# Order of the tensor engine's prologue in the two feed-forward phases: first hidden products against the first gate transpose

A Trainium2 kernel in raw Bass, reviewed for correctness before it was run.

## The reference

~~~python
import numpy as np
import jax
import jax.numpy as jnp
def _softmax(x, axis=-1):
    return jax.nn.softmax(x, axis=axis)
def _gelu(x):
    return jax.nn.gelu(x, approximate=True)
def _silu(x):
    return jax.nn.silu(x)
def _sigmoid(x):
    return jax.nn.sigmoid(x)
def _layernorm(x, axis=-1, eps=1e-05):
    m = jnp.mean(x, axis=axis, keepdims=True)
    v = jnp.var(x, axis=axis, keepdims=True)
    return (x - m) / jnp.sqrt(v + eps)
def _scatter_add(tgt, idx, src, axis=0):
    return tgt.at[idx].add(src)
def _segment_sum(src, seg, n):
    return jax.ops.segment_sum(src, seg, n)
kernel_name = 'mk_flamingo_gated_d2_seqx_r8_79eb75'
def setup_inputs(seed: int=0):
    np.random.seed(seed)
    _w = jnp.asarray
    def _rec_inputs():
        import jax
        import jax.numpy as jnp
        _rk = jax.random.key(seed)
        x = 0.0003765 + 1 * jax.random.normal(jax.random.fold_in(_rk, 1), (16, 128, 256), jnp.float32)
        _lenS = 128 - jax.random.randint(jax.random.fold_in(_rk, 7), (16,), 0, max(1, 128 // 4) + 1, jnp.int32)
        _lenS2 = 128 - jax.random.randint(jax.random.fold_in(_rk, 8), (16,), 0, max(1, 128 // 4) + 1, jnp.int32)
        _ctx_2048P = jax.random.normal(jax.random.fold_in(_rk, 11), (16, 16, 256), jnp.float32)
        _ctx_2048c = jax.random.dirichlet(jax.random.fold_in(_rk, 511), 0.3 * jnp.ones((16,), jnp.float32), (16, 128))
        _ctx_2048t = jnp.einsum('bsk,bkd->bsd', _ctx_2048c, _ctx_2048P)
        _ctx_2048t = _ctx_2048t * jax.lax.rsqrt(jnp.mean(jnp.square(_ctx_2048t)) + 1e-12) * 0.953939
        ctx_2048 = -0.000292821 + 1.00034 * (_ctx_2048t + 0.3 * jax.random.normal(jax.random.fold_in(_rk, 611), (16, 128, 256), jnp.float32))
        _g = jax.random.normal(jax.random.fold_in(_rk, 9001), (2, 2), jnp.float32)
        _g = jnp.sign(_g) * jnp.maximum(jnp.abs(_g), 1.0) + (_g == 0) * 1.0
        g_xattn = _g[0]
        g_ffn = _g[1]
        return (x, ctx_2048, g_xattn, g_ffn)
    x, ctx_2048, g_xattn, g_ffn = _rec_inputs()
    def _L0_xattn_setup():
        import jax, jax.numpy as jnp
        import numpy as np
        key = jax.random.key(seed)
        k1, k2, k3, k4, k5 = jax.random.split(key, 5)
        B, D_MODEL, L = (2, 128, 256)
        HEAD_DIM = 8
        H = D_MODEL // HEAD_DIM
        return {'k': jax.random.normal(k1, (B, D_MODEL, L), dtype=jnp.float32), 'v': jax.random.normal(k2, (B, D_MODEL, L), dtype=jnp.float32), 'q': jax.random.normal(k3, (B, D_MODEL, L), dtype=jnp.float32), 'ssm_kernel': jax.random.normal(k4, (H, L), dtype=jnp.float32), 'D': jax.random.normal(k5, (H,), dtype=jnp.float32), 'head_dim': HEAD_DIM}
    _L0_xattn_all = _L0_xattn_setup()
    _L0_xattn_in = {k: v for k, v in _L0_xattn_all.items() if k in ('ssm_kernel', 'D')}
    del _L0_xattn_all
    def _L0_ffn_setup():
        import jax, jax.numpy as jnp
        import numpy as np
        B, S, D = (2, 256, 256)
        E = 8
        TOPK = 2
        H_SHARED = 1024
        H_ROUTED = 128
        STD = 0.02
        key = jax.random.key(seed)
        ks = jax.random.split(key, 7)
        return {'x': jax.random.normal(ks[0], (B, S, D), jnp.float32), 'w12': jax.random.normal(ks[1], (E, 2 * H_ROUTED, D), jnp.float32) * STD, 'w3': jax.random.normal(ks[2], (E, D, H_ROUTED), jnp.float32) * STD, 'router_w': jax.random.normal(ks[3], (E, D), jnp.float32) * STD, 'expert_bias': jnp.zeros((E,), jnp.float32), 'sw1': jax.random.normal(ks[4], (H_SHARED, D), jnp.float32) * STD, 'sw2': jax.random.normal(ks[5], (H_SHARED, D), jnp.float32) * STD, 'sw3': jax.random.normal(ks[6], (D, H_SHARED), jnp.float32) * STD}
    _L0_ffn_all = _L0_ffn_setup()
    _L0_ffn_in = {k: v for k, v in _L0_ffn_all.items() if k in ('w12', 'w3', 'router_w', 'expert_bias', 'sw1', 'sw2', 'sw3')}
    del _L0_ffn_all
    def _L1_xattn_setup():
        import jax, jax.numpy as jnp
        import numpy as np
        HIDDEN = 256
        NUM_HEADS = 16
        HEAD_DIM = HIDDEN // NUM_HEADS
        CHUNK = 128
        SCALE = HEAD_DIM ** (-0.5)
        def _chunked_causal_attention(q, k, v):
            B, H, S, D = q.shape
            n_chunks = S // CHUNK
            kc = k.reshape(B, H, n_chunks, CHUNK, D).transpose(2, 0, 1, 3, 4)
            vc = v.reshape(B, H, n_chunks, CHUNK, D).transpose(2, 0, 1, 3, 4)
            j0s = jnp.arange(n_chunks) * CHUNK
            q_idx = jnp.arange(S)[:, None]
            k_off = jnp.arange(CHUNK)[None, :]
            out0 = jnp.zeros_like(q)
            m0 = jnp.full((B, H, S, 1), -jnp.inf, dtype=q.dtype)
            s0 = jnp.zeros((B, H, S, 1), dtype=q.dtype)
            def step(carry, inputs):
                out, m, s = carry
                kj, vj, j0 = inputs
                scores = jnp.einsum('bhqd,bhkd->bhqk', q, kj) * SCALE
                causal = j0 + k_off > q_idx
                scores = jnp.where(causal[None, None], -jnp.inf, scores)
                chunk_max = scores.max(axis=-1, keepdims=True)
                new_m = jnp.maximum(m, chunk_max)
                exp_old = jnp.exp(m - new_m)
                exp_c = jnp.exp(scores - new_m)
                new_s = s * exp_old + exp_c.sum(axis=-1, keepdims=True)
                out = out * (s / new_s) * exp_old + jnp.einsum('bhqk,bhkd->bhqd', exp_c / new_s, vj)
                return ((out, new_m, new_s), None)
            (out, _, _), _ = jax.lax.scan(step, (out0, m0, s0), (kc, vc, j0s))
            return out
        key = jax.random.key(seed)
        kq, kk, kv = jax.random.split(key, 3)
        B, S = (2, 512)
        return {'query': jax.random.normal(kq, (B, S, HIDDEN), dtype=jnp.float32), 'key': jax.random.normal(kk, (B, S, HIDDEN), dtype=jnp.float32), 'value': jax.random.normal(kv, (B, S, HIDDEN), dtype=jnp.float32)}
    _L1_xattn_all = _L1_xattn_setup()
    _L1_xattn_in = {k: v for k, v in _L1_xattn_all.items() if k in ()}
    del _L1_xattn_all
    def _L1_ffn_setup():
        import jax, jax.numpy as jnp
        import numpy as np
        D = 256
        M = 128
        E = 32
        K = 6
        G = 8
        KG = 4
        SH = 256
        SCALE = 2.5
        def _route(xf, Wr, br):
            T = xf.shape[0]
            s = jax.nn.sigmoid(xf @ Wr.T + br)
            sg = s.reshape(T, G, E // G)
            group_w = jax.lax.top_k(sg, 2)[0].sum(-1)
            top_g = jax.lax.top_k(group_w, KG)[1]
            gmask = jnp.zeros((T, G), bool).at[jnp.arange(T)[:, None], top_g].set(True)
            masked = jnp.where(gmask[:, :, None], sg, 0.0).reshape(T, E)
            idx = jax.lax.top_k(masked, K)[1]
            w = jnp.take_along_axis(s, idx, axis=1)
            w = w / (w.sum(-1, keepdims=True) + 1e-20)
            return (idx, w * SCALE)
        key = jax.random.key(seed)
        ks = jax.random.split(key, 7)
        w = 0.02
        return {'hidden_tensor': jax.random.normal(ks[0], (2, 256, D), dtype=jnp.float32), 'Wr': jax.random.normal(ks[1], (E, D), dtype=jnp.float32) * w, 'br': jax.random.normal(ks[2], (E,), dtype=jnp.float32) * w, 'W1': jax.random.normal(ks[3], (E, M, D), dtype=jnp.float32) * w, 'W2': jax.random.normal(ks[4], (E, D, M), dtype=jnp.float32) * w, 'Ws1': jax.random.normal(ks[5], (SH, D), dtype=jnp.float32) * w, 'Ws2': jax.random.normal(ks[6], (D, SH), dtype=jnp.float32) * w}
    _L1_ffn_all = _L1_ffn_setup()
    _L1_ffn_in = {k: v for k, v in _L1_ffn_all.items() if k in ('Wr', 'br', 'W1', 'W2', 'Ws1', 'Ws2')}
    del _L1_ffn_all
    return {'x': x, 'ctx_2048': ctx_2048, 'g_xattn': g_xattn, 'g_ffn': g_ffn, 'L0_xattn_ssm_kernel': _L0_xattn_in['ssm_kernel'], 'L0_xattn_D': _L0_xattn_in['D'], 'L0_ffn_w12': _L0_ffn_in['w12'], 'L0_ffn_w3': _L0_ffn_in['w3'], 'L0_ffn_router_w': _L0_ffn_in['router_w'], 'L0_ffn_expert_bias': _L0_ffn_in['expert_bias'], 'L0_ffn_sw1': _L0_ffn_in['sw1'], 'L0_ffn_sw2': _L0_ffn_in['sw2'], 'L0_ffn_sw3': _L0_ffn_in['sw3'], 'L1_ffn_Wr': _L1_ffn_in['Wr'], 'L1_ffn_br': _L1_ffn_in['br'], 'L1_ffn_W1': _L1_ffn_in['W1'], 'L1_ffn_W2': _L1_ffn_in['W2'], 'L1_ffn_Ws1': _L1_ffn_in['Ws1'], 'L1_ffn_Ws2': _L1_ffn_in['Ws2']}
def reference(x, ctx_2048, g_xattn, g_ffn, L0_xattn_ssm_kernel, L0_xattn_D, L0_ffn_w12, L0_ffn_w3, L0_ffn_router_w, L0_ffn_expert_bias, L0_ffn_sw1, L0_ffn_sw2, L0_ffn_sw3, L1_ffn_Wr, L1_ffn_br, L1_ffn_W1, L1_ffn_W2, L1_ffn_Ws1, L1_ffn_Ws2):
    import jax
    import jax.numpy as jnp
    def _L0_xattn_ref(k, v, q, ssm_kernel, D, head_dim):
        import jax, jax.numpy as jnp
        import numpy as np
        B, HD, L = k.shape
        H = HD // head_dim
        fft_size = 2 * L
        k_ = k.reshape(B, H, head_dim, L)
        v_ = v.reshape(B, H, head_dim, L)
        q_ = q.reshape(B, H, head_dim, L)
        kv = jnp.einsum('bhil,bhjl->bijhl', k_, v_)
        kv_f = jnp.fft.rfft(kv, n=fft_size)
        kernel_f = jnp.fft.rfft(ssm_kernel, n=fft_size)
        y = jnp.fft.irfft(kv_f * kernel_f, n=fft_size)[..., :L]
        out = y + kv * D[None, None, None, :, None]
        out = jnp.einsum('bijhl,bhil->bjhl', out, q_)
        out = jnp.transpose(out, (0, 2, 1, 3)).reshape(B, H * head_dim, L)
        return out.astype(k.dtype)
    def _L0_ffn_ref(x, w12, w3, router_w, expert_bias, sw1, sw2, sw3):
        import jax, jax.numpy as jnp
        import numpy as np
        B, S, D = (2, 256, 256)
        E = 8
        TOPK = 2
        H_SHARED = 1024
        H_ROUTED = 128
        STD = 0.02
        b, s, d = x.shape
        g = x @ sw1.T
        u = x @ sw2.T
        shared_out = jax.nn.silu(g) * u @ sw3.T
        scores = jax.nn.sigmoid(x @ router_w.T)
        selection_scores = scores + expert_bias
        _, top_idx = jax.lax.top_k(selection_scores, TOPK)
        top_scores = jnp.take_along_axis(scores, top_idx, axis=-1)
        top_scores = top_scores / (top_scores.sum(-1, keepdims=True) + 1e-09)
        flat_x = x.reshape(-1, d)
        T = flat_x.shape[0]
        flat_idx = top_idx.reshape(T, TOPK)
        flat_sc = top_scores.reshape(T, TOPK)
        combine = jnp.zeros((T, E), x.dtype).at[jnp.arange(T)[:, None], flat_idx].add(flat_sc)
        h12 = jnp.einsum('td,ehd->teh', flat_x, w12)
        h1, h2 = jnp.split(h12, 2, axis=-1)
        h = jax.nn.silu(h1) * h2
        out_e = jnp.einsum('teh,edh->ted', h, w3)
        routed_out = jnp.einsum('ted,te->td', out_e, combine).reshape(b, s, d)
        return shared_out + routed_out
    def _L1_xattn_ref(query, key, value):
        import jax, jax.numpy as jnp
        import numpy as np
        HIDDEN = 256
        NUM_HEADS = 16
        HEAD_DIM = HIDDEN // NUM_HEADS
        CHUNK = 128
        SCALE = HEAD_DIM ** (-0.5)
        def _chunked_causal_attention(q, k, v):
            B, H, S, D = q.shape
            n_chunks = S // CHUNK
            kc = k.reshape(B, H, n_chunks, CHUNK, D).transpose(2, 0, 1, 3, 4)
            vc = v.reshape(B, H, n_chunks, CHUNK, D).transpose(2, 0, 1, 3, 4)
            j0s = jnp.arange(n_chunks) * CHUNK
            q_idx = jnp.arange(S)[:, None]
            k_off = jnp.arange(CHUNK)[None, :]
            out0 = jnp.zeros_like(q)
            m0 = jnp.full((B, H, S, 1), -jnp.inf, dtype=q.dtype)
            s0 = jnp.zeros((B, H, S, 1), dtype=q.dtype)
            def step(carry, inputs):
                out, m, s = carry
                kj, vj, j0 = inputs
                scores = jnp.einsum('bhqd,bhkd->bhqk', q, kj) * SCALE
                causal = j0 + k_off > q_idx
                scores = jnp.where(causal[None, None], -jnp.inf, scores)
                chunk_max = scores.max(axis=-1, keepdims=True)
                new_m = jnp.maximum(m, chunk_max)
                exp_old = jnp.exp(m - new_m)
                exp_c = jnp.exp(scores - new_m)
                new_s = s * exp_old + exp_c.sum(axis=-1, keepdims=True)
                out = out * (s / new_s) * exp_old + jnp.einsum('bhqk,bhkd->bhqd', exp_c / new_s, vj)
                return ((out, new_m, new_s), None)
            (out, _, _), _ = jax.lax.scan(step, (out0, m0, s0), (kc, vc, j0s))
            return out
        B, S, _ = query.shape
        q = query.reshape(B, S, NUM_HEADS, HEAD_DIM).transpose(0, 2, 1, 3)
        k = key.reshape(B, S, NUM_HEADS, HEAD_DIM).transpose(0, 2, 1, 3)
        v = value.reshape(B, S, NUM_HEADS, HEAD_DIM).transpose(0, 2, 1, 3)
        out = _chunked_causal_attention(q, k, v)
        return out.transpose(0, 2, 1, 3).reshape(B, S, HIDDEN)
    def _L1_ffn_ref(hidden_tensor, Wr, br, W1, W2, Ws1, Ws2):
        import jax, jax.numpy as jnp
        import numpy as np
        D = 256
        M = 128
        E = 32
        K = 6
        G = 8
        KG = 4
        SH = 256
        SCALE = 2.5
        def _route(xf, Wr, br):
            T = xf.shape[0]
            s = jax.nn.sigmoid(xf @ Wr.T + br)
            sg = s.reshape(T, G, E // G)
            group_w = jax.lax.top_k(sg, 2)[0].sum(-1)
            top_g = jax.lax.top_k(group_w, KG)[1]
            gmask = jnp.zeros((T, G), bool).at[jnp.arange(T)[:, None], top_g].set(True)
            masked = jnp.where(gmask[:, :, None], sg, 0.0).reshape(T, E)
            idx = jax.lax.top_k(masked, K)[1]
            w = jnp.take_along_axis(s, idx, axis=1)
            w = w / (w.sum(-1, keepdims=True) + 1e-20)
            return (idx, w * SCALE)
        B, Tlen, C = hidden_tensor.shape
        xf = hidden_tensor.reshape(-1, C).astype(jnp.float32)
        T = xf.shape[0]
        idx, w = _route(xf, Wr, br)
        gate = jnp.zeros((T, E), w.dtype).at[jnp.arange(T)[:, None], idx].add(w)
        def step(acc, ew):
            w1, w2, g = ew
            h = jnp.square(jax.nn.relu(xf @ w1.T)) @ w2.T
            return (acc + g[:, None] * h, None)
        acc, _ = jax.lax.scan(step, jnp.zeros_like(xf), (W1, W2, gate.T))
        moe_out = acc.reshape(B, Tlen, C).astype(hidden_tensor.dtype)
        shared = jnp.square(jax.nn.relu(hidden_tensor @ Ws1.T)) @ Ws2.T
        return shared + moe_out
    x = x + jnp.tanh(g_xattn[0]) * _L0_xattn_ref(ctx_2048, ctx_2048, _layernorm(x, axis=-1), L0_xattn_ssm_kernel, L0_xattn_D, 8)
    x = x + jnp.tanh(g_ffn[0]) * _L0_ffn_ref(_layernorm(x, axis=-1), L0_ffn_w12, L0_ffn_w3, L0_ffn_router_w, L0_ffn_expert_bias, L0_ffn_sw1, L0_ffn_sw2, L0_ffn_sw3)
    x = x + jnp.tanh(g_xattn[1]) * _L1_xattn_ref(_layernorm(x, axis=-1), ctx_2048, ctx_2048)
    x = x + jnp.tanh(g_ffn[1]) * _L1_ffn_ref(_layernorm(x, axis=-1), L1_ffn_Wr, L1_ffn_br, L1_ffn_W1, L1_ffn_W2, L1_ffn_Ws1, L1_ffn_Ws2)
    return x
_drawn_inputs = setup_inputs
def setup_inputs(seed=0):
    import zlib
    import numpy as np
    out = dict(_drawn_inputs(seed))
    spreads = {'g_ffn': (-1.0, 0.6), 'L0_ffn_expert_bias': (0.0, 0.8)}
    factors = {'L0_ffn_w12': 8.0,
     'L0_ffn_w3': 8.0,
     'L0_ffn_router_w': 8.0,
     'L0_ffn_sw1': 8.0,
     'L0_ffn_sw2': 8.0,
     'L0_ffn_sw3': 8.0,
     'L1_ffn_Wr': 8.0,
     'L1_ffn_br': 8.0,
     'L1_ffn_W1': 8.0,
     'L1_ffn_W2': 8.0,
     'L1_ffn_Ws1': 8.0,
     'L1_ffn_Ws2': 8.0}
    for name, (base, spread) in spreads.items():
        noise = np.random.default_rng([zlib.crc32(name.encode()), seed]).standard_normal(out[name].shape)
        drawn = base * np.exp(spread * noise) if base else spread * noise
        out[name] = jnp.asarray(drawn.astype(out[name].dtype))
    for name, factor in factors.items():
        out[name] = (out[name] * factor).astype(out[name].dtype)
    return out
~~~

## The kernel before

This version deadlocked:

~~~text
DeadlockException: Deadlock detected!
simulate(): machine quiescent with 43 timeline(s) still parked — deadlock:
  core 0 I-5953: parked on SemWait { wait: SyncWait { sync_type: semaphore, id: 221, ant_name: Some("f1_gates_t_copied"), wait_mode: sem_ge_imm, wait_value: Some(1), wait_reg: None }, receive_overhead_ns: 0 }
  core 0 I-6433: parked on SemWait { wait: SyncWait { sync_type: semaphore, id: 236, ant_name: Some("f1_t_done"), wait_mode: sem_ge_imm, wait_value: Some(5), wait_reg: None }, receive_overhead_ns: 35 }
  core 0 I-6435: parked on DeviceAcquire { device: Engine { engine: Pool, component: WAIT_STAGE }, role: OTHER, parts: DeviceParts { mask: 65535, mode: 0 } }
  core 0 I-6437: parked on DeviceAcquire { device: Engine { engine: Pool, component: WAIT_STAGE }, role: OTHER, parts: DeviceParts { mask: 65535, mode: 0 } }
  core 0 I-6439: parked on DeviceAcquire { device: Engine { engine: Pool, component: WAIT_STAGE }, role: OTHER, parts: DeviceParts { mask: 65535, mode: 0 } }
  core 0 I-6441: parked on DeviceAcquire { device: Engine { engine: Pool, component: WAIT_STAGE }, role: OTHER, parts: DeviceParts { mask: 65535, mode: 0 } }
  core 0 I-6633: parked on SemWait { wait: SyncWait { sync_type: semaphore, id: 220, ant_name: Some("f1_gates_t"), wait_mode: sem_ge_imm, wait_value: Some(1), wait_reg: None }, receive_overhead_ns: 8 }
[cut]
~~~

Parts that the change does not touch are left out, as marked.

~~~python
from contextlib import ExitStack
import concourse.bass as bass
from concourse import mybir
F32 = mybir.dt.float32
F32R = mybir.dt.float32r
BF16 = mybir.dt.bfloat16
ALU = mybir.AluOpType
ACT = mybir.ActivationFunctionType
AX_X = mybir.AxisListType.X
P = 128
NB = 16
D = 256
T = NB * P
NH0, HD0 = 16, 8
NH1, HD1 = 16, 16
E0, E1 = 8, 32
U0 = 1024 // P + E0
U1 = E1 + 256 // P
TOP0, TOP1, G1, KG1 = 2, 6, 8, 4
SCALE1 = HD1 ** -0.5
ROUTE_SCALE = 2.5
BLK = 512
NBLK = T // BLK
BPB = BLK // P
EPS = 1e-5
FILL = -1.0e30
TAKEN = -2.0e30
S = 4
# ... lines 29 to 37 left out
def build(nc, x, ctx_rev, ctx_rev_t, ctx_nat, ctx_nat_t, g_x, g_f, kpad, d_skip, wu0, rw0, eb0, wu1, rw1, br1,
          ident_c, anti_c, identb_c, rowmask_c, headmask_c, causal_c, out):
    top = ExitStack()
    with top:
        def sb(name, shape, dt=F32, ctx=top):
            return ctx.enter_context(nc.sbuf_tensor(name, shape, dt))
        def sem(name):
            return top.enter_context(nc.semaphore(name))
        bank = [top.enter_context(nc.psum_tensor(f"bank{i}", [P, 2, 512], F32)) for i in range(4)]
        def bk(i):
            return bank[i // 2][:, i % 2, :]
        X = sb("X", [P, NB, D])
# ... lines 50 to 56 left out
        gates0 = nc.dram_tensor("gates0", (U0, T), F32, kind="Internal").ap()
        gates1 = nc.dram_tensor("gates1", (U1, T), F32, kind="Internal").ap()
# ... lines 59 to 79 left out
        with pa:
            KR = sb("k_rows", [P, 2, 4, D], ctx=pa)
            KA = sb("k_signed_hi", [P, 2, 4, D], F32R, pa)
            K4 = sb("k_terms", [P, 2, 4, D], F32R, pa)
            cRT = sb("ctx_rev_t_sb", [P, 2, T], ctx=pa)
            TM = sb("toeplitz", [P, 4, 4, 384], ctx=pa)
# ... lines 86 to 89 left out
            KM = sb("k_masked", [P, 2, 4, 4, D], F32R, pa)
# ... lines 91 to 95 left out
            VP = sb("v_padded", [P, 2, 2, 4, P], ctx=pa)
            W = sb("w_decayed", [P, 4, 2, 384], ctx=pa)
# ... lines 98 to 120 left out
            NPAIR = NB * 8
# ... lines 122 to 370 left out
        def feed_forward(tag, E, U, gated, rw, rbias, wu, gates, tgcol, route, final):
            WC = 768 if gated else 512
            HB = 2 if gated else 4
            LA = 1 if gated else 2
            WA = 2 if gated else 1
            YL = 0 if gated else 1
            NU = NBLK * U
            pf = ExitStack()
            with pf:
# ... lines 380 to 412 left out
                G = sb(f"G{tag}", [P, S, BLK], F32, pf)
# ... lines 414 to 437 left out
                TAIL = (U // S - 1) * S
# ... lines 439 to 441 left out
                with nc.Block() as block:
# ... lines 443 to 585 left out
                        x_hi(0)
                        x_hi(1)
                        logits_t_copy(0)
                        for N in range(WA):
                            w_hi(N, N, 16)
                        logits_t_copy(1)
                        sigmoid(0)
                        gates_t_copy(0)
                        sigmoid(1)
                        walk(act, unit, between)
                        epilogue(NBLK - 1)
                    @block.vector
                    def _(dve):
                        dve.sem_inc(s_yd if gated else s_wo, S)
                        dve.sem_inc(s_td, S)
                        dve.sem_inc(s_xa, 2)
                        def w_lo(N, slot):
                            dve.wait_ge(s_wh, N + 1)
                            dve.tensor_tensor(wlo[:, slot, :], wraw[:, slot, :], whi[:, slot, :].bitcast(F32),
                                              ALU.subtract).then_inc(s_wo, 1)
                        def y_lo(N, slot):
                            dve.wait_ge(s_yh, N + 1)
                            dve.tensor_tensor(ylo[:, slot, :], y[:, slot, :], yhi[:, slot, :].bitcast(F32),
                                              ALU.subtract).then_inc(s_yl, 1)
                        def unit(blk, N, n, slot, landed):
                            if not gated and not (is_int(N) and N + WA >= NU):
                                w_lo(N + WA, (slot + WA) % S)
                            dve.wait_ge(s_ac, N + 1)
                            dve.wait_ge(s_yd, N + 1)
                            if gated:
                                dve.tensor_tensor(t[:, slot, :], bank[slot % HB][:, 1, :], r[:, slot, :], ALU.mult).then_inc(s_td, 1)
                                dve.wait_ge(s_gl[slot], landed)
                                dve.wait_ge(s_td, N + S + 1)
                                dve.tensor_tensor(y[:, slot, :], t[:, slot, :], G[:, slot, :], ALU.mult).then_inc(s_yd, 1)
                            else:
                                dve.wait_ge(s_gl[slot], landed)
                                dve.tensor_tensor(t[:, slot, :], r[:, slot, :], G[:, slot, :], ALU.mult).then_inc(s_td, 1)
                            if YL == 0:
                                y_lo(N, slot)
                            elif not (is_int(N) and N == 0):
                                y_lo(N - 1, (slot - 1) % S)
                        def epilogue(blk):
                            if YL == 1 and blk == NBLK - 1:
                                y_lo(NU - 1, (NU - 1) % S)
                            dve.wait_ge(s_ot, blk + 1)
                            for i in range(2):
                                xv = X[:, blk * BPB + 2 * i:blk * BPB + 2 * i + 2, :].rearrange("p b d -> p (b d)")
                                last = dve.tensor_tensor(xv, acc(blk)[:, i, :], xv, ALU.add)
                            last.then_inc(s_xa, 1)
                            if not final:
                                dve.wait_ge(s_xa, blk + 3)
                                for b in range(blk * BPB, (blk + 1) * BPB):
                                    dve.bn_stats(stats[:, b, :], X[:, b, :]).then_inc(s_xs, 1)
                        def normed(m):
                            if m > 1:
                                dve.wait_ge(s_t, m - 1)
                            for j in range(BPB):
                                b = m * BPB + j
                                last = dve.tensor_scalar(xn[:, m % 2, j, :], X[:, b, :], mv[:, b, 0:1], rstd[:, b:b + 1],
                                                         ALU.subtract, ALU.mult)
                            last.then_inc(s_n, 1)
                        def x_lo(m):
                            dve.wait_ge(s_h, m + 1)
                            for c in range(2):
                                tok = slice(m * BLK, (m + 1) * BLK)
                                last = dve.tensor_tensor(xl[:, c, tok], prep_banks(m)[c], xh[:, c, tok].bitcast(F32), ALU.subtract)
                            last.then_inc(s_l, 1)
                        def logits(m):
                            dve.wait_ge(s_lg, m + 1)
                            if m > 0:
                                dve.wait_ge(s_sg, m)
                            rt.logits(dve, prep_banks(m)[1][:, 0:BPB * E].rearrange("p (b e) -> p b e", e=E), s_lgc)
                        def gates_of(m):
                            dve.wait_ge(s_sg, m + 1)
                            if m > 0:
                                dve.wait_ge(s_gT, m)
                            rt.gates(dve, s_gt)
                        def between(blk, n):
                            if n == 0 and blk == 0:
                                gates_of(1)
                            if n == 2 and blk > 0:
                                epilogue(blk - 1)
                            if blk + 2 < NBLK:
                                if n == 1:
                                    normed(blk + 2)
                                if n == 3:
                                    x_lo(blk + 2)
                                if n == TAIL + 2:
                                    logits(blk + 2)
                                if n == TAIL + 3:
                                    gates_of(blk + 2)
                        variances(dve, s_ag, 0, s_v)
                        rt.constants(dve)
                        dve.wait_ge(s_rw, 1)
                        dve.tensor_tensor(rwl[:], rwf[:], rwh[:].bitcast(F32), ALU.subtract).then_inc(s_rw, 1)
                        dve.wait_ge(s_r, 1)
                        normed(0)
                        normed(1)
                        x_lo(0)
                        x_lo(1)
                        for N in range(0 if gated else WA):
                            w_lo(N, N)
                        logits(0)
                        gates_of(0)
                        logits(1)
                        walk(dve, unit, between)
                        epilogue(NBLK - 1)
                    @block.tensor
                    def _(pe):
                        pe.sem_inc(s_od, S)
                        def h_prod(blk, N, slot):
                            pe.wait_ge(s_wo, S + N + 1)
                            if gated:
                                pe.wait_ge(s_td, N + S - HB + 1)
                            else:
                                pe.wait_ge(s_ac, N - HB + 1) if not (is_int(N) and N < HB) else None
                            xs = slice(blk * BLK, (blk + 1) * BLK)
                            for a in range(2 if gated else 1):
                                o = bank[slot % HB][:, a, :] if gated else bk(slot % HB)
                                m = 0
                                for c in range(2):
                                    wc = slice(a * D + c * P, a * D + (c + 1) * P)
                                    for w_, x_ in ((whi, xh), (whi, xl), (wlo, xh)):
                                        last = pe.matmul(o, w_[:, slot, wc], x_[:, c, xs], start=(m == 0), stop=(m == 5))
                                        m += 1
                            last.then_inc(s_hd, 1)
                        def o_prod(blk, N, n, slot):
                            pe.wait_ge(s_yl, N + 1)
                            first = is_int(n) and n == 0
                            end = is_int(n) and n == U - 1
                            if first:
                                pe.wait_ge(s_xa, blk + 1)
                                pe.wait_ge(s_gc, (1, 3, 4, 4)[blk])
                            for c in range(2):
                                wc = slice(WC - D + c * P, WC - D + (c + 1) * P)
                                for m, (w_, y_) in enumerate(((whi, yhi), (whi, ylo), (wlo, yhi))):
                                    last = pe.matmul(acc(blk)[:, c, :], w_[:, slot, wc], y_[:, slot, :],
                                                     start=(first and m == 0), stop=(end and m == 2), skip_group_check=True)
                            last.then_inc(s_od, 1)
                        def unit(blk, N, n, slot, landed):
                            if not (is_int(N) and N + LA >= NU):
                                nxt = blk + 1 if is_int(n) and n + LA >= U else blk
                                h_prod(nxt, N + LA, (slot + LA) % S)
                            o_prod(blk, N, n, slot)
                        def epilogue(blk):
                            pe.wait_ge(s_os, blk + 1)
                            for j in range(BPB):
                                for c in range(2):
                                    last = pe.transpose(acc(blk)[:, j // 2, (j % 2) * D + c * P:(j % 2) * D + (c + 1) * P],
                                                        os_[:, c, j * P:(j + 1) * P], ident[:])
                            last.then_inc(s_ot, 1)
                        def transposed(m):
                            pe.wait_ge(s_n, m + 1)
                            if m == 2:
                                pe.wait_ge(s_gc, 2)
                            if m == 3:
                                pe.wait_ge(s_xa, 3)
                            for c in range(2):
                                for j in range(BPB):
                                    last = pe.transpose(prep_banks(m)[c][:, j * P:(j + 1) * P], xn[:, m % 2, j, c * P:(c + 1) * P], ident[:])
                            last.then_inc(s_t, 1)
                        def logits_t(m):
                            pe.wait_ge(s_l, m + 1)
                            tok = slice(m * BLK, (m + 1) * BLK)
                            i = 0
                            for c in range(2):
                                for w_, x_ in ((rwh, xh), (rwh, xl), (rwl, xh)):
                                    last = pe.matmul(prep_banks(m)[0][0:E, :], w_[:, c, :], x_[:, c, tok], start=(i == 0), stop=(i == 5))
                                    i += 1
                            last.then_inc(s_lt, 1)
                        def logits(m):
                            pe.wait_ge(s_lc, m + 1)
                            for j in range(BPB):
                                last = pe.transpose(prep_banks(m)[1][:, j * E:(j + 1) * E], lts[:, j * P:(j + 1) * P], ident[0:E, 0:E])
                            last.then_inc(s_lg, 1)
                        def gates_t(m):
                            pe.wait_ge(s_gt, m + 1)
                            for j in range(BPB):
                                last = pe.transpose(prep_banks(m)[0][0:U, j * P:(j + 1) * P], gt[:, j, :], ident[:])
                            last.then_inc(s_gT, 1)
                        def between(blk, n):
                            if n == 1 and blk > 0:
                                epilogue(blk - 1)
                            if n == 1 and blk == 0:
                                gates_t(1)
                            if blk + 2 < NBLK:
                                if n == 2:
                                    transposed(blk + 2)
                                if n == TAIL:
                                    logits_t(blk + 2)
                                if n == TAIL + 1:
                                    logits(blk + 2)
                                if n == TAIL + 3:
                                    gates_t(blk + 2)
                        pe.wait_ge(s_rw, 2)
                        for m in range(2):
                            transposed(m)
                        for m in range(2):
                            logits_t(m)
                            logits(m)
                        for N in range(LA):
                            h_prod(0, N, N)
                        gates_t(0)
                        walk(pe, unit, between)
                        epilogue(NBLK - 1)
        def top_k(dve, step, pd, rd, m8, n, k):
            for b in range(BPB):
                last = dve.max(m8[:, b, :], pd[:, b, 0:n])
            step(last)
            step(dve.memset(m8[:, :, k:8], FILL))
            for b in range(BPB):
                last = dve.match_replace(rd[:, b, :], m8[:, b, :], pd[:, b, :], TAKEN)
            step(last)
        class Route0:
            def __init__(self, ctx, lg, gt, bias, s_ro):
                self.lg, self.gt, self.bias, self.st = lg, gt, bias, Steps(s_ro)
                self.sc = sb("sc0", [P, BPB, E0], F32, ctx)
                self.pd = sb("pd0", [P, BPB, E0 + 6], F32, ctx)
                self.rd = sb("rd0", [P, BPB, E0 + 6], F32, ctx)
                self.m8 = sb("m80", [P, BPB, 8], F32, ctx)
                self.wt = sb("wt0", [P, BPB, E0], F32, ctx)
                self.sm = sb("sm0", [P, BPB], F32, ctx)
                self.rc = sb("rc0", [P, BPB], F32, ctx)
            def constants(self, dve):
                self.st.up(dve.memset(self.pd[:], FILL))
                self.st.up(dve.memset(self.gt[:], 1.0))
                dve.wait_ge(self.st.sem, self.st.n)
            def logits(self, dve, src, ready):
                dve.tensor_copy(self.lg[:], src).then_inc(ready, 1)
            def gates(self, dve, ready):
                def step(ins):
                    dve.wait_ge(self.st.sem, self.st.up(ins))
                step(dve.tensor_tensor(self.pd[:, :, 0:E0], self.sc[:], self.bias[:].unsqueeze(1).broadcast_to((P, BPB, E0)), ALU.add))
                top_k(dve, step, self.pd, self.rd, self.m8, E0, TOP0)
                step(dve.tensor_tensor(self.wt[:], self.rd[:, :, 0:E0], self.pd[:, :, 0:E0], ALU.not_equal))
                step(dve.tensor_tensor(self.wt[:], self.wt[:], self.sc[:], ALU.mult))
                step(dve.tensor_reduce(self.sm[:], self.wt[:], AX_X, ALU.add))
                step(dve.tensor_scalar(self.sm[:], self.sm[:], 1e-9, None, ALU.add))
                step(dve.reciprocal(self.rc[:], self.sm[:]))
                dve.tensor_tensor(self.gt[:, :, 0:E0], self.wt[:], self.rc[:].unsqueeze(2).broadcast_to((P, BPB, E0)),
                                  ALU.mult).then_inc(ready, 1)
        class Route1:
            def __init__(self, ctx, lg, gt, bias, s_ro):
                self.lg, self.gt, self.bias, self.st = lg, gt, bias, Steps(s_ro)
                self.sc = sb("sc1", [P, BPB, E1], F32, ctx)
                self.hi = [sb(f"hi1{i}", [P, BPB, G1], F32, ctx) for i in range(2)]
                self.lo = [sb(f"lo1{i}", [P, BPB, G1], F32, ctx) for i in range(2)]
                self.gd = sb("gd1", [P, BPB, G1 + 8 - KG1], F32, ctx)
                self.gr = sb("gr1", [P, BPB, G1 + 8 - KG1], F32, ctx)
                self.gm = sb("gm1", [P, BPB, G1], F32, ctx)
                self.pd = sb("pd1", [P, BPB, E1 + 8 - TOP1], F32, ctx)
                self.rd = sb("rd1", [P, BPB, E1 + 8 - TOP1], F32, ctx)
                self.m8 = sb("m81", [P, BPB, 8], F32, ctx)
                self.wt = sb("wt1", [P, BPB, E1], F32, ctx)
                self.sm = sb("sm1", [P, BPB], F32, ctx)
                self.rc = sb("rc1", [P, BPB], F32, ctx)
            def constants(self, dve):
                self.st.up(dve.memset(self.pd[:], FILL))
                self.st.up(dve.memset(self.gd[:], FILL))
                self.st.up(dve.memset(self.gt[:], 1.0))
                dve.wait_ge(self.st.sem, self.st.n)
            def logits(self, dve, src, ready):
                dve.tensor_tensor(self.lg[:], src, self.bias[:].unsqueeze(1).broadcast_to((P, BPB, E1)), ALU.add).then_inc(ready, 1)
            def gates(self, dve, ready):
                st = self.st
                def step(ins):
                    dve.wait_ge(st.sem, st.up(ins))
                q = self.sc[:].rearrange("p b (g k) -> p b g k", k=E1 // G1)
                for i in range(2):
                    a, c = q[:, :, :, 2 * i], q[:, :, :, 2 * i + 1]
                    st.up(dve.tensor_tensor(self.hi[i][:], a, c, ALU.max))
                    st.up(dve.tensor_tensor(self.lo[i][:], a, c, ALU.min))
                dve.wait_ge(st.sem, st.n)
                for i in range(2):
                    st.up(dve.tensor_tensor(self.lo[i][:], self.lo[i][:], self.hi[i][:], ALU.add))
                st.up(dve.tensor_tensor(self.gm[:], self.hi[0][:], self.hi[1][:], ALU.add))
                dve.wait_ge(st.sem, st.n)
                step(dve.tensor_tensor(self.lo[0][:], self.lo[0][:], self.lo[1][:], ALU.max))
                step(dve.tensor_tensor(self.gd[:, :, 0:G1], self.lo[0][:], self.gm[:], ALU.max))
                top_k(dve, step, self.gd, self.gr, self.m8, G1, KG1)
                step(dve.tensor_tensor(self.gm[:], self.gr[:, :, 0:G1], self.gd[:, :, 0:G1], ALU.not_equal))
                for k in range(E1 // G1):
                    last = dve.tensor_tensor(self.pd[:, :, 0:E1].rearrange("p b (g k) -> p b g k", k=E1 // G1)[:, :, :, k],
                                             q[:, :, :, k], self.gm[:], ALU.mult)
                step(last)
                top_k(dve, step, self.pd, self.rd, self.m8, E1, TOP1)
                step(dve.tensor_tensor(self.wt[:], self.rd[:, :, 0:E1], self.pd[:, :, 0:E1], ALU.not_equal))
                step(dve.tensor_tensor(self.wt[:], self.wt[:], self.sc[:], ALU.mult))
                step(dve.tensor_reduce(self.sm[:], self.wt[:], AX_X, ALU.add))
                step(dve.tensor_scalar(self.sm[:], self.sm[:], 1e-20, None, ALU.add))
                step(dve.reciprocal(self.rc[:], self.sm[:]))
                step(dve.tensor_tensor(self.wt[:], self.wt[:], self.rc[:].unsqueeze(2).broadcast_to((P, BPB, E1)), ALU.mult))
                dve.tensor_scalar(self.gt[:, :, 0:E1], self.wt[:], ROUTE_SCALE, None, ALU.mult).then_inc(ready, 1)
        feed_forward("f0", E0, U0, True, rw0, eb0, wu0, gates0, 2, Route0, False)
        pc = ExitStack()
        with pc:
            KT = sb("ctx_nat_t_sb", [P, 2, T], ctx=pc)
            headmask = sb("headmask", [P, 8], ctx=pc)
            causal = sb("causal", [P, 4, P], BF16, pc)
            identb = sb("identb", [P, P], BF16, pc)
            KP = sb("k_heads", [P, 2, 2, 8, P], ctx=pc)
            V = sb("v_slot", [P, 2, D + HD1], ctx=pc)
            xn = sb("xn_c", [P, 2, D], ctx=pc)
            rstdq = sb("rstd_scaled", [P, NB], ctx=pc)
            qT = sb("q_t", [P, 2, 2, P], ctx=pc)
            nmax = sb("neg_max", [P, 2, NH1], ctx=pc)
            Pr = sb("probs", [P, 8, P], ctx=pc)
            den = sb("den", [P, 2, NH1], ctx=pc)
            rden = sb("rden", [P, 2, NH1], ctx=pc)
            PT = sb("probs_t", [P, 2, 4, P], ctx=pc)
            oT = sb("o_t", [P, 4, P], ctx=pc)
            ov = sb("o_norm", [P, D], ctx=pc)
            s_v, s_r = rstd_part("c")
            s_ag = sem("c_moments")
            s_cl = [sem(f"c_k_loaded{i}") for i in range(2)]
            s_vl = [sem(f"c_v_loaded{i}") for i in range(2)]
            s_vz = sem("c_v_pad_zeroed")
            s_cc = sem("c_consts")
            s_kp = sem("c_k_ready")
            s_n = sem("c_normed")
            s_xt = sem("c_x_t")
            s_qt = sem("c_q_ready")
            s_s = sem("c_scores")
            s_m = sem("c_max")
            s_e = sem("c_exp")
            s_pt = sem("c_probs_t")
            s_pc = sem("c_probs_t_copied")
            s_pv = sem("c_quads_done")
            s_oe = sem("c_out_t_copied")
            s_ot = sem("c_out_ready")
            s_xd = sem("c_residual")
            s_sd = sem("c_dve_step")
            s_rq = sem("c_rstd_scaled")
            def batches(eng, batch):
                batch(0, 0, False, True)
                batch(1, 1, True, True)
                with eng.Fori(1, NB // 2 - 1) as i:
                    for u in range(2):
                        batch(i * 2 + u, u, True, True)
                batch(NB - 2, 0, True, True)
                batch(NB - 1, 1, True, False)
            with nc.Block() as block:
                @block.sync
                def _(sp):
                    sp.dma_start(headmask[:], headmask_c).then_inc(s_cc, 16)
                    sp.dma_start(causal[:], causal_c).then_inc(s_cc, 16)
                    sp.dma_start(identb[:], identb_c).then_inc(s_cc, 16)
                    for i in range(2):
                        ht = slice(T // 2 * i, T // 2 * (i + 1))
                        sp.dma_start(KT[:, :, ht], ctx_nat_t.rearrange("(c p) t -> p c t", p=P)[:, :, ht]).then_inc(s_cl[i], 16)
                    with sp.Fori(0, NB // 2) as i:
                        for u in range(2):
                            sp.wait_ge(s_pv, 8 * i + (4 * u + 4))
                            sp.dma_start(V[:, u, 0:D], ctx_nat[bass.ds(i * 2 * P + u * P, P), :]).then_inc(s_vl[u], 16)
                @block.gpsimd
                def _(pool):
                    pool.memset(V[:, :, D:D + HD1], 0.0).then_inc(s_vz, 1)
                    pool.wait_ge(s_v, 1)
                    pool.tensor_tensor(rstd[:], vpe[:], mhalf[:], ALU.pow).then_inc(s_r, 1)
                    def operands(b, u):
                        pool.wait_ge(s_s, 4 * b + 4)
                        for c in range(2):
                            last = pool.tensor_tensor(KP[:, u, c, :, :], KT[:, c, bass.ds(b * P, P)].unsqueeze(1).broadcast_to((P, 8, P)),
                                                      headmask[:].unsqueeze(2).broadcast_to((P, 8, P)), ALU.mult)
                        last.then_inc(s_kp, 1)
                    pool.wait_ge(s_cc, 48)
                    for i in range(2):
                        pool.wait_ge(s_cl[i], 16)
                        with pool.Fori(0, NB // 4) as j:
                            for u in range(2):
                                operands(8 * i + j * 2 + u, u)
                @block.tensor
                def _(pe):
                    pe.sem_inc(s_s, 8)
                    pe.sem_inc(s_xt, 2)
                    pe.sem_inc(s_pt, 2)
                    pe.sem_inc(s_pv, 8)
                    pe.sem_inc(s_ot, 1)
                    pe.wait_ge(s_cc, 48)
                    pe.wait_ge(s_vz, 1)
                    def queries(b, u, first=False):
                        pe.wait_ge(s_n, b + 1)
                        if not first:
                            pe.wait_ge(s_xd, b)
                        for c in range(2):
                            last = pe.transpose(bk(7)[:, c * P:(c + 1) * P], xn[:, u, c * P:(c + 1) * P], ident[:])
                        last.then_inc(s_xt, 1)
                    def scores(b, u, t):
                        if t == 0:
                            pe.wait_ge(s_kp, b + 1)
                            pe.wait_ge(s_qt, b + 1)
                        pe.wait_ge(s_e, 16 * b + 4 * t + 4)
                        pe.matmul(bk(t), identb[:], causal[:].rearrange("p h k -> p (h k)"), start=True, stop=False)
                        h = 4 * (t % 2)
                        pe.matmul(bk(t), qT[:, u, t // 2, :], KP[:, u, t // 2, h:h + 4, :].rearrange("p h k -> p (h k)"),
                                  start=False, stop=True).then_inc(s_s, 1)
                    def probs_t(b, u, t):
                        pe.wait_ge(s_pc, 4 * b + t + 1)
                        for h in range(4):
                            pe.wait_ge(s_e, 16 + 16 * b + 4 * t + h + 1)
                            last = pe.transpose(bk(4 + t % 2)[:, h * P:(h + 1) * P], Pr[:, (4 * t + h) % 8, :], ident[:])
                        last.then_inc(s_pt, 1)
                    def values(b, u, t, loads):
# ... lines 989 to 1120 left out
def kernel(**inputs):
# ... lines 1122 to 1141 left out
    arrays = {
# ... lines 1143 to 1152 left out
        "causal_c": np.tile(np.where(p[None, :] > p[:, None], -1e30, 0.0), (1, 4)).reshape(P, 4, P).astype(bf16),
# ... lines 1154 to 1156 left out
    for name, v in arrays.items():
        v = np.ascontiguousarray(v)
        feeds[f"in_{name}"] = v
        aps.append(nc.dram_tensor(f"in_{name}", v.shape, mybir.dt.from_np(v.dtype), kind="ExternalInput").ap())
    aps.append(nc.dram_tensor("out_y", (T, D), F32, kind="ExternalOutput").ap())
# ... lines 1162 to 1165 left out
~~~

## The change

The feed-forward phases run the tensor engine ahead of the elementwise engines by `LA` hidden products, one for the gated phase and two for the squared-ReLU phase. The prologue now issues the first hidden product, then transposes block 0's gates, then issues any further look-ahead products. The gate copy, and the gate loads behind it, can then proceed before the second unit's weights have been split. The gated phase keeps its instruction order, because its look-ahead is one.

~~~diff
--- before.py
+++ after.py
@@ -782,11 +782,12 @@
                             transposed(m)
                         for m in range(2):
                             logits_t(m)
                             logits(m)
-                        for N in range(LA):
+                        h_prod(0, 0, 0)
+                        gates_t(0)
+                        for N in range(1, LA):
                             h_prod(0, N, N)
-                        gates_t(0)
                         walk(pe, unit, between)
                         epilogue(NBLK - 1)
         def top_k(dve, step, pd, rd, m8, n, k):
             for b in range(BPB):
~~~

## The check

The check is the build for the chip, then a run in the instruction-level simulator with its race detector on. The run must end, and the outputs must be finite and agree with the reference within bounds. The ways it can end:

A. it passes
B. a data race: two accesses to the same memory (SBUF, PSUM or DRAM) that nothing orders, a PSUM bank conflict among them
C. a semaphore race: a wait that different increments can meet, or an increment or clear that is not ordered with a wait and can change what the wait sees
D. deadlock or hang: instructions wait on each other for ever, whether the build finds the cycle, the simulator stops, or the run times out
E. NaN or inf turns up in an output or on the way
F. wrong values: finite, but they differ from the reference by more than the check allows
G. a read of memory that was never written or still holds another tile's data, or an access out of bounds
H. the build refuses the kernel: no space, an operand or instruction that the hardware rules do not allow, or a check of the builder such as low-precision accumulation
I. the chip stops the program with an error

## The review, before the run

**What the old order did.** In f1, `LA = 2` and `WA = 1`. `h_prod(0, 1, 1)` waits `s_wo >= S + N + 1 = 6`. `s_wo` starts at 4, the prologue's `w_lo(0, 0)` makes it 5, and the sixth increment is `w_lo(1, 1)` at the head of DVE's `unit(0)`. That waits `s_wh >= 2`. ACT's prologue splits only weight 0, so the second split comes in its walk, behind `gates_t_copy(0)`. That copy needs `s_gT >= 1` from `gates_t(0)`, which PE placed after `h_prod(0, 1, 1)`. The cycle matches the parked waits on `f1_gates_t` and `f1_gates_t_copied`.

**New prologue, f1.**
- `h_prod(0, 0, 0)` needs `s_wo >= 5`. `w_lo(0)` follows `x_lo(1)` on DVE and ACT's `w_hi(0, 0, 16)`. Neither needs gates.
- `gates_t(0)` needs `s_gt >= 1`. The chain is PE `logits(0)`, DVE `logits(0)`, ACT `sigmoid(0)`, DVE `gates_of(0)`, all ahead of the walks.
- ACT then passes `gates_t_copy(0)` and `sigmoid(1)`. The latter's input, DVE `logits(1)`, needs `s_lg >= 2` and `s_sg >= 1`, both available.
- `h_prod(0, 1, 1)` now gets its sixth increment from `unit(0)`. The old cycle is gone.

**f0.** `range(1, 1)` is empty, so its instruction order is unchanged.

**PSUM.** Ungated hidden products use `bk(0..3)`, which are tensors 0 and 1. The waits `s_gc, (1, 3, 4, 4)[blk]`, and `s_xa >= 3` before `transposed(3)`, imply that preparation shares the accumulator banks. Swapping `gates_t(0)` with `h_prod(0, 1, 1)` therefore moves no conflict. `gates_t(0)` overwrites logits banks only after `s_gt`, which follows their readers. The first `o_prod` still waits `s_gc >= 1`.

**Buffers.** `gates_of(1)` waits `s_gT >= 1` before rewriting `gt`. Hidden-bank reuse is held by `s_ac >= N - HB + 1`. No increment or wait value changed.

**Steady state, f1.** PE's unit N issues `h_prod(N + 2)`, which needs `w_lo(N + 2)` from DVE's unit N+1. `o_prod(N)` needs `y_lo(N)` from the same unit, since `YL = 1`. So ACT and DVE work in `between(n)` may depend only on PE's `between(n - 1)` or earlier. The visible placements keep this:
- PE epilogue at n = 1, DVE epilogue at n = 2.
- `transposed` at 2, `x_lo` at 3.
- PE `logits` at TAIL+1 = 29, DVE `logits` at 30.
- DVE `gates_of` and PE `gates_t` both at 31. This is safe because here PE waits for DVE.
- `gates_of(1)` at n = 0 uses only prologue signals.

The first trips work. `h_prod(2)` waits for `w_lo(2)`, which follows `t(0)`, whose G load follows the now-released gate copy. `y_lo(0)` follows `t(1)`, whose hidden product 1 is already issued.

**End of walk.** N = 134 and 135 skip look-ahead products, and N = 135 skips `w_lo`. The DVE epilogue emits `y_lo(135)`, which completes the last `o_prod`.

**Least trusted place.** ACT's `unit` and `between` are not shown. If `gates_t_copy(1)` sat at n = 1, or a later gate copy at TAIL+3, the same cycle would recur inside f1. PE reaches that transpose only after products needing ACT's next unit. An ACT unit that waited for `y_hi(N)` before splitting weight N+1 would also lock, since DVE puts `w_lo(N + 1)` ahead of `t(N)`. f0 would tolerate either, so its progress proves nothing here. The consistent one-step lag on DVE suggests ACT follows the same rule, and `transposed(2)` waiting `s_gc >= 2` at n = 2 is compatible with a copy at n = 2.

Arithmetic, shapes and dtypes are untouched.

A 0.62, B 0.06, C 0.03, D 0.22, E 0.01, F 0.04, G 0.01, H 0.01, I 0.00

Forecast: A

## The result

The version passed the check.

## Why

The only difference between a version that deadlocked and one that passed is the position of `gates_t(0)` in the tensor engine's prologue, so that position decides the result.

**The old cycle, in code order (f1: `LA = 2`, `WA = 1`, `S = 4`).**
- PE issued `h_prod(0, 0, 0)`, then `h_prod(0, 1, 1)`, then `gates_t(0)`.
- ACT issues `w_hi(0, 0, 16)`, then later `gates_t_copy(0)`, `sigmoid(1)` and `walk(act, unit, between)`.
- DVE issues `w_lo(0, 0)` in its prologue. `w_lo(1, 1)` heads its `unit` for N = 0.

PE's second product waits `pe.wait_ge(s_wo, S + N + 1)`, that is 6. `dve.sem_inc(..., S)` gives 4 and `w_lo(0)` makes 5. The sixth increment is `w_lo(1)`, behind `dve.wait_ge(s_wh, N + 1)`, that is 2. The loop over `range(WA)` splits only weight 0, so the second split must come from ACT's walk, which stands behind `gates_t_copy(0)`. That copy needs the transpose PE had placed after the waiting product. The printed waits on `f1_gates_t` and `f1_gates_t_copied`, both at 1, and on `f1_t_done` at 5 fit: no gate transpose and no first `t`.

**Why the new order breaks it.** `h_prod(0, 0, 0)` needs only `s_wo >= 5`, from work ahead of every gate operation. `gates_t(0)` then waits `pe.wait_ge(s_gt, m + 1)`. PE's `logits(0)`, DVE's `logits(0)`, ACT's `sigmoid(0)` and DVE's `gates_of(0)` supply it, all in prologues. ACT can then pass the copy and enter its walk even while PE stands at `s_wo >= 6`, because the transpose that the copy needs is already issued.

**What the move did not disturb.**
- f0: `LA = 1` makes `range(1, LA)` empty, so its instruction order is identical.
- PSUM: ungated hidden products write `bk(slot % HB)` with `HB = 4`, banks 0 to 3. The gate transpose writes `prep_banks(0)[0]`. Its definition is left out, but the race detector reported nothing.
- The rows `gates_t(0)` overwrites in that bank were read before `s_gt` could rise, because the logits chain leads to the gates.
- `gt` is rewritten by `gates_of(1)` only after `dve.wait_ge(s_gT, m)`.
- The first accumulation of block 0 still waits `(1, 3, 4, 4)[blk]` copies.

**Slips.** Leaving `gates_t(0)` after the look-ahead loop is the earlier try, and it deadlocked. Raising f1's `WA` to 2 would put the second split in both prologues and should also remove this cycle; not run. Placing a later block's gate copy on ACT one step too early could rebuild the cycle inside the walk; not run.

**Not settled.** ACT's `unit` and `between` and the `walk` helper are left out. The pass shows they do not lock with this order, not why. The deadlock list is cut and gives no engine for the semaphore waits, so each waiter is matched by semaphore name and value.

## On a chip

The cross-engine waits in this change are counted semaphores, so by the code the removed cycle does not depend on timing. For PSUM sharing the evidence here is the race detector's silence in the simulator; the Trainium skill's page "PSUM — Partial Sum Buffer" says the chip does not arbitrate two engines in one bank and quadrant but raises a collision error. No run on a chip is shown.

## The review in hindsight

The review was right. The deciding step was counting `s_wo` to 6, placing its sixth increment behind ACT's gate copy, and then checking that the whole chain to `gates_t(0)` lies "all ahead of the walks". It also saw that `range(1, 1)` leaves f0 untouched.

The sentence "The cycle matches the parked waits" claims a match only, and that holds. The tool lines name semaphores and values but no engine for those waits. DVE's `gates_of(1)` also waits for `s_gT` at 1, but it first waits for `s_sg` at 2, and ACT's `sigmoid(1)`, which by its use gives that second increment, stands behind `gates_t_copy(0)`. So in the old order DVE could not have reached its `s_gT` wait, and ACT's copy is the waiter that the visible order leaves. The count over code order carries the argument.

The 0.22 on a deadlock rested on ACT's `unit` and `between`, which are left out above. Naming them as the least trusted place was fair, since the visible lines could not close that question.

## What to carry to other kernels

When one engine runs ahead by more units than another engine's prologue prepares, write down which loop trip supplies each look-ahead wait and what that engine must pass before reaching it. Any instruction of the first engine that this passing depends on, directly or through a third engine, has to come before the waiting one in the first engine's order. Recheck this whenever one body serves several depths: here the old order got through f0, with a look-ahead of one, and locked in f1, with a look-ahead of two and one weight split in the prologues.
